# A change to a kernel

A Trainium2 kernel in raw Bass. Each change is traced through the code before it is run; then its result is given, and at the end why.

## The inputs

From the reference program:

~~~python
kernel_name = 'mk_xattn_seq_d2_seqx_r4_9bab84'
~~~

The reference program's inputs, by name, type and shape:

~~~text
x: float32 [8, 256, 256]
ctx_768: float32 [8, 77, 192]
mask_BxS2_if1: int32 [8, 77]
L0_xattn_ln1_g: float32 [4, 256]
L0_xattn_ln1_b: float32 [4, 256]
L0_xattn_w_qkv: float32 [4, 256, 3072]
L0_xattn_w_sa_o: float32 [4, 1024, 256]
L0_xattn_b_sa_o: float32 [4, 256]
L0_xattn_ln2_g: float32 [4, 256]
L0_xattn_ln2_b: float32 [4, 256]
L0_xattn_w_q: float32 [4, 256, 1024]
L0_xattn_w_kv: float32 [4, 192, 2048]
L0_xattn_w_ca_o: float32 [4, 1024, 256]
L0_xattn_b_ca_o: float32 [4, 256]
L0_xattn_ln3_g: float32 [4, 256]
L0_xattn_ln3_b: float32 [4, 256]
L0_xattn_w_ff1: float32 [4, 256, 1024]
L0_xattn_b_ff1: float32 [4, 1024]
L0_xattn_w_ff2: float32 [4, 1024, 256]
L0_xattn_b_ff2: float32 [4, 256]
L1_xattn_Wq: float32 [256, 2048]
L1_xattn_Wk: float32 [192, 2048]
L1_xattn_Wv: float32 [192, 2048]
L1_xattn_Wo: float32 [2048, 256]
L1_xattn_gamma: float32 [256]
L1_xattn_beta: float32 [256]
~~~

## The kernel

This version passes the check below. Parts that the changes do not touch are left out, as marked.

~~~python
from contextlib import ExitStack
import concourse.bass as bass
from concourse import mybir
F32 = mybir.dt.float32
F32R = mybir.dt.float32r
I32 = mybir.dt.int32
ALU = mybir.AluOpType
ACT = mybir.ActivationFunctionType
AX = mybir.AxisListType
P = 128
L = 4
B = 8
S = 256
C = 256
H = 16
D = 64
KC = 77
KP = 78
HF = 8
EPS = 1e-5
SCALE = D ** -0.5
SCALE_F = 256 ** -0.5
NPAIR = H // 2
CH = 1024
NA_LOW, NB, NC, NA_HIGH = 4, 8, 4, 4
PER_LAYER = NA_LOW + NB + NC + NA_HIGH
NSTREAM = NA_HIGH + L * PER_LAYER
NCHUNK = NSTREAM + 12
# ... lines 29 to 38 stand in the diff
LAYER_VUSES = (A_VUSES + B_VUSES) * B
O_AT = 0
QK_AT = [4 * CH, 6 * CH, 7 * CH, 2 * CH]
V_AT = [5 * CH, 5 * CH + 512, 3 * CH, 3 * CH + 512]
LOW_ORDER = [0, 3, 2, 1]
def build(nc, x, ctx_t, mask, wts, par, rows, rows_f, out):
    with ExitStack() as ctx:
        def sb(name, shape, dt=F32):
            return ctx.enter_context(nc.sbuf_tensor(name, shape, dt))
        def sem(name):
            return ctx.enter_context(nc.semaphore(name))
# ... lines 50 to 56 left out
        prob = sb("prob", [P, 2, 512])
        with nc.sbuf_tensor("landed", [P, 6 * CH], F32) as landed:
            pass
        qkh, qkl = sb("qkh", [P, 2, 512], F32R), sb("qkl", [P, 2, 512], F32R)
        vhl = sb("vhl", [P, 2, 2, 4, 128], F32R)
        pth, ptl = sb("pth", [P, 2, 512], F32R), sb("ptl", [P, 2, 512], F32R)
        part = sb("part", [P, S])
# ... lines 64 to 69 stand in the diff
        ident = sb("ident", [P, P])
        stats = sb("stats", [P, 2, 6])
        mv = sb("mv", [P, 2, 2])
# ... lines 73 to 78 left out
        nmax = sb("nmax", [P, 2, 4])
        nbias = sb("nbias", [P, 2, 4])
        psums = sb("psums", [P, 2, 4])
        rsum = sb("rsum", [P, 2, 4])
        sc = [ctx.enter_context(nc.psum_tensor(f"sc{i}", [P, 512], F32)) for i in range(2)]
        pt = [ctx.enter_context(nc.psum_tensor(f"pt{i}", [P, 512], F32)) for i in range(2)]
        pv = [ctx.enter_context(nc.psum_tensor(f"pv{i}", [P, 512], F32)) for i in range(2)]
        pj = ctx.enter_context(nc.psum_tensor("pj", [P, 512], F32))
        po = ctx.enter_context(nc.psum_tensor("po", [P, 512], F32))
        def f(ap):
            return ap.bitcast(F32)
        x_in = sem("x_in")
        par_in = sem("par_in")
        pn_in = sem("pn_in")
        x_rest = sem("x_rest")
# ... lines 94 to 96 left out
        w_lo = sem("w_lo")
        setup_g = sem("setup_g")
        setup_v = sem("setup_v")
# ... lines 100 to 108 left out
        pj_full = sem("pj_full")
        pj_hi = sem("pj_hi")
        pj_free = sem("pj_free")
# ... lines 112 to 123 stand in the diff
        a_tp = sem("a_tp")
        a_ph = sem("a_ph")
        a_pl = sem("a_pl")
        a_pv = sem("a_pv")
        a_pc = sem("a_pc")
        a_ot = sem("a_ot")
        a_oh = sem("a_oh")
        a_ol = sem("a_ol")
        a_op = sem("a_op")
# ... lines 133 to 139 stand in the diff
        b_tp = sem("b_tp")
        b_ph = sem("b_ph")
        b_pl = sem("b_pl")
        b_pv = sem("b_pv")
        b_pc = sem("b_pc")
        b_ot = sem("b_ot")
        b_oh = sem("b_oh")
        b_ol = sem("b_ol")
# ... lines 148 to 184 left out
        GIVEN = 1
# ... lines 186 to 188 left out
        def mm3(pe, o, w, m, start, stop, lint=False):
            (wh, wl), (mh, ml) = w, m
            pe.matmul(o, wh, mh, start=start, stop=False, skip_group_check=lint)
            pe.matmul(o, wh, ml, start=False, stop=False, skip_group_check=lint)
            return pe.matmul(o, wl, mh, start=False, stop=stop, skip_group_check=lint)
# ... lines 194 to 201 left out
        W0, W1 = (w0h, w0l), (w1h, w1l)
        def following(b, mode):
            return 0 if mode == "last" else b + 1
# ... lines 205 to 227 left out
        def ln_stats(dve, b, n):
            for q in range(2):
                last = dve.bn_stats(stats[:, q, :], xs(b)[:, q, :])
            last.then_inc(ln_st, 1)
            dve.wait_ge(ln_st, n + 1)
            dve.memset(pace[:, :], 0.0)
            for q in range(2):
                last = dve.bn_aggr(mv[:, q, :], stats[:, q, :])
            last.then_inc(ln_mv, 1)
# ... lines 237 to 241 left out
        def ln_apply(dve, b, n):
            dve.wait_ge(ln_rs, n + 1)
            dve.wait_ge(ln_hT, n + GIVEN)
            for q in range(2):
                last = dve.tensor_scalar(norm[:, q, :], xs(b)[:, q, :], mv[:, q, 0:1], rstd[:, q:q + 1],
                                         ALU.subtract, ALU.mult)
            last.then_inc(ln_nm, 1)
        def ln_turn(pe, use, n, bank=pj, full=pj_full, free=pj_free):
            pe.wait_ge(ln_nm, n + 1)
            pe.wait_ge(free, use - 1 + GIVEN)
            for c in range(2):
                for q in range(2):
                    last = pe.transpose(bank[:, c * S + q * P:c * S + (q + 1) * P],
                                        norm[:, q, c * P:(c + 1) * P], ident[:, :])
            last.then_inc(full, 1)
        def ln_raw(dve, st, use, bank=pj, full=pj_full, hi=pj_hi, free=pj_free):
            dve.wait_ge(full, use)
            gb = pk[:, (st - 1) * 4:st * 4] if st else pn[:, :]
            for c in range(2):
                dve.tensor_scalar(htr[:, c, :], bank[:, c * S:(c + 1) * S], gb[:, c:c + 1],
                                  gb[:, 2 + c:3 + c], ALU.mult, ALU.add).then_inc((hi, free)[c], 1)
        def ln_hi(act, use, free=pj_free):
            act.wait_ge(free, use + GIVEN)
            act.activation(hTh[:, :, :], htr[:, :, :], ACT.Copy).then_inc(ln_hh, 1)
        def ln_lo(dve, n):
            dve.wait_ge(ln_hh, n + 1)
            dve.tensor_tensor(hTl[:, :, :], htr[:, :, :], f(hTh[:, :, :]), ALU.subtract).then_inc(ln_hT, 1)
        def first_dst(k):
            return cols(W0, (4 + k) * CH, (5 + k) * CH)
        def split_half(pool, reg, dst, before, i):
            n, half_ = before + i // 2, i % 2
            if half_ == 0:
                pool.wait_ge(stg_in, (n - 2) * 16)
            src = staged[:, half_ * 512:(half_ + 1) * 512]
            if isinstance(dst, int):
                hi, lo = (w[:, dst + half_ * 512:dst + half_ * 512 + 512] for w in reg)
            else:
                hi, lo = (w[:, bass.ds(dst + half_ * 512, 512)] for w in reg)
            pool.tensor_tensor(hi, src, ones[:, :].to_broadcast([P, 512]), ALU.mult).then_inc(w_hi, 1)
            pool.wait_ge(w_hi, n * 2 + half_ + 1)
# ... lines 282 to 288 stand in the diff
        def low_hi(act, l, i):
            src, (hi, lo) = low_half(i)
            if i % 2 == 0:
                act.wait_ge(stg_in, (l * PER_LAYER + NA_HIGH + i // 2 - 2) * 16)
            act.activation(hi, src, ACT.Copy).then_inc(w_hi, 1)
        def low_lo(pool, l, i):
            src, (hi, lo) = low_half(i)
            pool.wait_ge(w_hi, (l * PER_LAYER + NA_HIGH) * 2 + i + 1)
            last = pool.tensor_tensor(lo, src, f(hi), ALU.subtract)
            if i % 2:
                last.then_inc(w_lo, 1)
        def a_qk_pe(pe, i, use, ln):
            pe.wait_ge(pj_free, use - 1 + GIVEN)
            pe.wait_ge(ln_hT, ln + GIVEN)
            at = QK_AT[i // 2] + (i % 2) * 512
            for qk in range(2):
                for c in range(2):
                    w = at + qk * 256 + c * P
                    last = mm3(pe, pj[:, qk * S:(qk + 1) * S], cols(W0, w, w + P),
                               (hTh[:, c, :], hTl[:, c, :]), c == 0, c == 1)
# ... lines 309 to 319 stand in the diff
            pe.wait_ge(v_free, use - 1 + GIVEN)
            pe.wait_ge(ln_hT, ln + GIVEN)
            for kt in ((0, 1) if tile is None else (tile,)):
                for c in range(2):
                    w = V_AT[i] + c * 256
                    last = mm3(pe, vb[:, kt * 256:(kt + 1) * 256],
                               (hTh[:, c, kt * P:(kt + 1) * P], hTl[:, c, kt * P:(kt + 1) * P]),
                               cols(W0, w, w + 256), c == 0, c == 1)
            last.then_inc(v_full, 1)
# ... lines 329 to 335 left out
        def a_v_act(act, v, use):
            hi, lo, src = v_parts(v)
            act.wait_ge(v_full, use)
            act.activation(hi, src, ACT.Copy).then_inc(v_hi, 1)
        def a_v_dve(dve, v, use):
# ... lines 341 to 392 stand in the diff
                    qs = slice(q * P, (q + 1) * P)
                    w = O_AT + p * 256
# ... lines 395 to 504 stand in the diff
            dve.tensor_tensor(xs(b), po[:, :].rearrange("p (q c) -> p q c", q=2), xs(b), ALU.add)\
                .then_inc(done, 1)
        def add_bias(pool, b, st):
            bias = brow[:, st:st + 1, :].to_broadcast([P, 2, C])
            pool.tensor_tensor(xs(b), xs(b), bias, ALU.add).then_inc(xb, 1)
        def pair_split(pool, out_sem, count_out, hi_sem, lo_sem, count, m):
            pool.wait_ge(out_sem, count_out)
            pool.tensor_tensor(oth[:, m, :], otr[:, m, :], ones[:, :].to_broadcast([P, S]), ALU.mult)\
                .then_inc(hi_sem, 1)
# ... lines 514 to 539 stand in the diff
                add_bias(pool, b, 0)
        BQ, BK, BV, BO = 0, 2 * CH, 4 * CH, 6 * CH
        def ctxs(t, e, b, n):
# ... lines 543 to 547 left out
        def b_qk_pe(pe, i, use, ln, ctx_b):
            pe.wait_ge(pj_free, use - 1 + GIVEN)
            pe.wait_ge(ln_hT, ln + GIVEN)
            for c in range(2):
                w = BQ + i * 256 + c * P
                mm3(pe, pj[:, 0:S], cols(W1, w, w + P), (hTh[:, c, :], hTl[:, c, :]), c == 0, c == 1)
            w = BK + i * 256
            mm3(pe, pj[:, S:S + KP], cols(W1, w, w + P),
                (ctxs(cTh, 0, ctx_b, KP), ctxs(cTl, 0, ctx_b, KP)), True, False)
            last = mm2_rest(pe, pj[:, S:S + KP], cols(W1, w + P, w + 2 * P), (ctxs(cTh, 1, ctx_b, KP), None),
                            True, "moving")
            last.then_inc(pj_full, 1)
# ... lines 560 to 566 stand in the diff
            last.then_inc(pj_hi, 1)
# ... lines 568 to 574 stand in the diff
                                         pj[r, S:S + KP], f(kbk[r, m, j * KP:(j + 1) * KP]), ALU.subtract)
            last.then_inc(pj_free, 1)
        def b_v_pe(pe, i, use):
            pe.wait_ge(v_free, use - 1 + GIVEN)
# ... lines 579 to 582 left out
            last.then_inc(v_full, 1)
        def b_v_act(act, i, use):
            act.wait_ge(v_full, use)
            act.activation(vhl[0:KC, i % 2, 0, :, 0:D], vb[0:KC, 0:256].rearrange("p (h d) -> p h d", h=4),
                           ACT.Copy).then_inc(v_hi, 1)
# ... lines 588 to 592 left out
        def b_slot_pe(pe, a, p, mode, b):
# ... lines 594 to 605 left out
            if new:
# ... lines 607 to 613 left out
                for q in range(2):
                    qs = slice(q * P, (q + 1) * P)
# ... lines 616 to 637 left out
            if old(5) and (new or p - 5 < 0):
# ... lines 639 to 642 left out
                for q in range(2):
                    qs = slice(q * P, (q + 1) * P)
# ... lines 645 to 648 left out
        def b_slot_act(act, a, p, mode):
# ... lines 650 to 657 left out
            if new:
                if not (p == 7 and mode == "last"):
                    if p >= 1 or mode != "first":
                        act.wait_ge(b_sc, a.pairs + p)
# ... lines 662 to 664 left out
            if old(3) and (new or p - 3 < 0):
                act.wait_ge(b_pv, N(3))
                if old(4):
                    act.wait_ge(b_ot, a.pairs2 + (p - 4) * 2 + 2)
                for j in range(2):
                    src, dst = (slice(D, P), slice(0, D)) if j == 0 else (slice(0, D), slice(D, P))
                    last = act.activation(part[dst, :], pv[0][src, j * S:(j + 1) * S], ACT.Copy)
# ... lines 672 to 685 stand in the diff
                if old(3):
                    act.wait_ge(b_pv, N(3))
                b_v_act(act, p // 2, a.vuses + B_V_OF[p // 2])
        def b_slot_dve(dve, a, p, mode, b):
# ... lines 690 to 692 left out
            if old(1) and (new or p - 1 < 0):
                n = (p - 1) % 2
                dve.wait_ge(b_ex, N(1))
                dve.reciprocal(rsum[:, n, :], psums[:, n, :]).then_inc(b_rc, 1)
# ... lines 697 to 700 left out
            if old(2) and (new or p - 2 < 0):
                dve.wait_ge(b_ph, N(2))
                dve.tensor_tensor(ptl[0:KC, m, :], pt[m][0:KC, :], f(pth[0:KC, m, :]), ALU.subtract)\
                    .then_inc(b_pl, 1)
            if new:
# ... lines 706 to 713 stand in the diff
                    ln_lo(dve, a.lns + 1)
            if p == 7 and mode != "last":
                context_to_fixed(dve, b + 1, v_free, a.vuses + B_VUSES + GIVEN)
            if old(3) and (new or p - 3 < 0):
                n = (p - 3) % 2
                dve.wait_ge(b_pc, N(3))
                if old(5):
                    dve.wait_ge(b_ol, N(5))
                for j in range(2):
                    r = slice(D * j, D * j + D)
                    dve.tensor_tensor(otr[r, n, :], pv[0][r, j * S:(j + 1) * S], part[r, :], ALU.add)\
                        .then_inc(b_ot, 1)
# ... lines 726 to 738 left out
        def b_slot_pool(pool, a, p, mode, b, l):
            new, old = mode != "tail", (lambda k: p - k >= 0 or mode != "first")
            N = lambda k: a.pairs + (p - k) + 1
            if old(1) and (new or p - 1 < 0):
                n = (p - 1) % 2
                pool.wait_ge(b_rc, N(1))
                v = prob[:, n, 0:4 * KC].rearrange("p (g k) -> p g k", g=4)
                pool.tensor_tensor(v, v, rsum[:, n, :].unsqueeze(2).to_broadcast([P, 4, KC]), ALU.mult)\
                    .then_inc(b_nm, 1)
            if old(4) and (new or p - 4 < 0):
                if old(6):
                    pool.wait_ge(b_op, N(6))
                pair_split(pool, b_ot, a.pairs2 + (p - 4) * 2 + 2, b_oh, b_ol, N(4), p % 2)
            if new and p in (0, 4):
                split_half(pool, W0, b * CH, l * PER_LAYER + b + NA_HIGH + NA_LOW + NB, p // 4)
            if new and p == 2:
                ln_rstd(pool, a.lns + 1)
            if new and p == 5:
                pool.wait_ge(ln_nm, a.lns + 1)
# ... lines 758 to 762 left out
        def c_slot_pe(pe, a, m, mode):
# ... lines 764 to 779 left out
            if new:
                pe.wait_ge(ln_hT, a.lns + 1 + GIVEN)
# ... lines 782 to 789 left out
                project()
            if new and m == 4:
                ln_turn(pe, a.uses + 1, a.lns + 1)
# ... lines 793 to 806 stand in the diff
                ln_hi(act, a.uses + 1)
            if m >= 4 or mode != "first":
# ... lines 809 to 842 left out
        def run(eng, stage, l, bar, pre, slot, slots, tails):
            def at(b):
                return At(eng, l, b, stage)
# ... lines 846 to 866 left out
        MB = brow[:, :, :].rearrange("p m n -> p (m n)")[:, 0:B * KC]
# ... lines 868 to 929 left out
            def turn(t):
                pe.wait_ge(f_xc, t + 1)
                for c in range(2):
                    for q in range(2):
                        last = pe.transpose(pj[:, c * S + q * P:c * S + (q + 1) * P],
                                            norm[:, q, c * P:(c + 1) * P], ident[:, :])
                last.then_inc(f_tt, 1)
# ... lines 937 to 1063 left out
        def final_dve(dve):
# ... lines 1065 to 1089 left out
            def slot(t, b4, k, mode):
                new, old = mode != "tail", (lambda j: k - j >= 0 or mode != "first")
                N = lambda j: t * 4 + (k - j) + 1
                if old(1) and (new or k < 1):
# ... lines 1094 to 1097 left out
                    hi, lo = vo_dst((k - 1) % 4)
# ... lines 1099 to 1104 left out
                if new:
# ... lines 1106 to 1110 left out
                    bias = MB[:, span(t * KC, KC)].unsqueeze(1).to_broadcast([P, 4, KC])
# ... lines 1112 to 1171 left out
        def _(sp):
# ... lines 1173 to 1183 left out
            sp.dma_start(staged[:, :], wts[NA_HIGH, :, :]).then_inc(stg_in, 16)
            with sp.Fori(NA_HIGH + 1, NSTREAM) as k:
                sp.wait_ge(w_lo, k)
# ... lines 1187 to 1193 left out
        def _(pe):
            pe.wait_ge(setup_g, 2)
            ln_turn(pe, 1, 0, vb, v_full, v_free)
# ... lines 1197 to 1211 stand in the diff
            layers(pe, body)
            final_pe(pe)
        @block.scalar
        def _(act):
            def params(l):
                act.dma_start(pk[:, :], par[bass.ds(l, 1), :, 4:20].rearrange("o p n -> p (o n)"))\
                    .then_inc(par_in, 16)
                act.dma_start(brow[:, :, :], rows[bass.ds(l, 1), :, :].rearrange("o r c -> (o r c)")
                              .partition_broadcast(P).rearrange("p (r c) -> p r c", r=3))\
                    .then_inc(par_in, 16)
            act.dma_start(pn[:, :], par[0, :, 0:4]).then_inc(pn_in, 16)
            for k in (1, 2, 3):
                act.wait_ge(first_in[k - 1], 16)
                if k == 1:
                    act.wait_ge(w_hi, 2)
                act.activation(first_dst(k)[0], landing[(None, 6, 7, 0)[k]], ACT.Copy).then_inc(w_hi, 2)
# ... lines 1228 to 1239 stand in the diff
                run(act, 1, l, 3 * l + 2, pre_b, lambda a, p, mode, b: b_slot_act(act, a, p, mode), NPAIR, 3)
                run(act, 2, l, 3 * l + 3, lambda a: None,
                    lambda a, m, mode, b: c_slot_act(act, a, m, mode), 8, 2)
# ... lines 1243 to 1245 left out
        def _(dve):
            dve.sem_inc(pj_free, GIVEN)
            dve.sem_inc(v_free, GIVEN)
            dve.sem_inc(ln_hT, GIVEN)
# ... lines 1250 to 1257 stand in the diff
            dve.tensor_copy(hi, staged[:, :]).then_inc(w_hi, 2)
            dve.wait_ge(w_hi, 2)
            dve.tensor_tensor(lo, staged[:, :], f(hi), ALU.subtract).then_inc(w_lo, 1)
# ... lines 1261 to 1263 left out
            ln_lo(dve, 0)
            dve.wait_ge(w_hi, 4)
            dve.tensor_tensor(first_dst(1)[1], landing[6], f(first_dst(1)[0]), ALU.subtract).then_inc(w_lo, 1)
# ... lines 1267 to 1273 stand in the diff
                    lambda a, m, mode, b: c_slot_dve(dve, a, m, mode, b), 8, 4)
            layers(dve, body)
            final_dve(dve)
        @block.gpsimd
        def _(pool):
            pool.memset(ident[:, :], 0.0).then_inc(setup_g, 1)
            pool.wait_ge(setup_g, 1)
            pool.affine_select(out=ident[:, :], in_=ident[:, :], compare_op=ALU.not_equal, fill=1.0, base=0,
                               pattern=[[-1, P]], channel_multiplier=1).then_inc(setup_g, 1)
# ... lines 1283 to 1286 left out
            last.then_inc(setup_g, 1)
            pool.wait_ge(setup_g, 3)
            for e, raw in enumerate((ctx_raw0, ctx_raw1)):
                last = pool.tensor_tensor(cTl[:, e, :], raw, f(cTh[:, e, :]), ALU.subtract)
            last.then_inc(setup_g, 1)
            pool.wait_ge(w_lo, 2)
            for k in (2, 3):
                pool.wait_ge(w_hi, 2 * k + 2)
                hi, lo = first_dst(k)
# ... lines 1296 to 1302 stand in the diff
                    lambda a, m, mode, b: c_slot_pool(pool, a, m, mode, b), 8, 0)
            layers(pool, body)
            final_pool(pool)
# ... lines 1306 to 1378 left out
~~~

## The check

Each version is built for the chip and then run in the instruction-level simulator with its race detector on. The run must end, and the outputs must be finite and agree with the reference within bounds. A version can fail by a data race, a semaphore race, a deadlock, NaN or inf, wrong values, a read of memory that it has not written, or a refusal by the build. The simulator fills memory that was never written with NaN and refuses most reads of bytes that still belong to an earlier tile. The race detector takes semaphore waits and drains, with what follows from them, as order. Queue order serves between TensorE's matmuls and transposes, except in the row-tile case below; on another engine it does not order a compute instruction's write after an earlier compute instruction's read, whatever the distance. It also counts as data races, when nothing orders them, two engines on one PSUM bank and 32-partition quadrant, reads included; two matmuls from different row tiles of one tiling mode into one bank and quadrant; and two Pool instructions in which different Q7 cores both read or both write the same 16 partitions, the cores being counted from each operand's start partition. A wait on an engine's compute instruction covers its earlier compute instructions. Most reads of SBUF or PSUM bytes last written under another tensor's name are refused, padding included.

## Change 1, to the kernel above

~~~diff
--- before.py
+++ after.py
@@ -29,10 +29,10 @@
 CW = B * KP
 QK_USES = NPAIR * B
 LAYER_USES = 2 * QK_USES + B
-A_V = {1: (0, 1), 3: (1, 0), 5: (1, 1), 7: (2, 0), 9: (2, 1), 11: (3, None), 15: (0, 0)}
-A_LN = 8
-A_VNTH = {h: n + 1 for n, h in enumerate(sorted([*A_V, A_LN]))}
-A_V_DONE = [A_VNTH[1], A_VNTH[5], A_VNTH[9], A_VNTH[11]]
+A_V = {0: (0, 1), 1: (1, 0), 2: (1, 1), 3: (2, 0), 4: (2, 1), 5: (3, None), 7: (0, 0)}
+A_VNTH = {0: 1, 1: 2, 2: 3, 3: 4, 4: 5, 5: 7, 7: 8}
+A_LN, A_LN_USE = 5, 6
+A_V_DONE = [1, 3, 5, 7]
 A_VUSES = 8
 B_VUSES = 5
 B_V_OF = [1, 2, 3, 5]
@@ -64,6 +64,7 @@
         otr = sb("otr", [P, 2, S])
         oth, otl = sb("oth", [P, 2, S], F32R), sb("otl", [P, 2, S], F32R)
         cTh, cTl = sb("cTh", [P, 2, CW], F32R), sb("cTl", [P, 2, CW], F32R)
+        kbk = sb("kbk", [P, 2, 4 * KP], F32R)
         brow = sb("brow", [P, 3, C])
         pk = sb("pk", [P, 16])
         pn = sb("pn", [P, 4])
@@ -112,12 +113,10 @@
         v_full = sem("v_full")
         v_hi = sem("v_hi")
         v_free = sem("v_free")
-        zeroed = sem("zeroed")
         ctx_in = sem("ctx_in")
         ctx_b = sem("ctx_b")
         a_sc = sem("a_sc")
         a_mx = sem("a_mx")
-        a_nb = sem("a_nb")
         a_ex = sem("a_ex")
         a_rc = sem("a_rc")
         a_nm = sem("a_nm")
@@ -133,7 +132,6 @@
         a_xr = sem("a_xr")
         b_sc = sem("b_sc")
         b_mx = sem("b_mx")
-        b_nb = sem("b_nb")
         b_ex = sem("b_ex")
         b_rc = sem("b_rc")
         b_nm = sem("b_nm")
@@ -282,7 +280,7 @@
             last = pool.tensor_tensor(lo, src, f(hi), ALU.subtract)
             if half_:
                 last.then_inc(w_lo, 1)
-        LOW_SLOT = {0: 0, 1: 1, 3: 2, 4: 3, 6: 4, 7: 5, 9: 6, 10: 7}
+        LOW_SLOT = {0: (0, 1), 1: (2, 3), 3: (4, 5), 5: (6, 7)}
         def low_half(i):
             at = LOW_ORDER[i // 2] * CH + i % 2 * 512
             return staged[:, i % 2 * 512:i % 2 * 512 + 512], cols(W0, at, at + 512)
@@ -309,11 +307,14 @@
             last.then_inc(pj_full, 1)
         def a_qk_act(act, i, use):
             act.wait_ge(pj_full, use)
-            act.activation(qkh[:, i % 2, :], pj[:, :], ACT.Copy).then_inc(pj_hi, 1)
+            act.activation(qkh[:, i % 2, 0:S], pj[:, 0:S], ACT.Copy, scale=SCALE)
+            act.activation(qkh[:, i % 2, S:2 * S], pj[:, S:2 * S], ACT.Copy).then_inc(pj_hi, 1)
         def a_qk_dve(dve, i, use):
             dve.wait_ge(pj_hi, use)
-            dve.tensor_tensor(qkl[:, i % 2, :], pj[:, :], f(qkh[:, i % 2, :]), ALU.subtract).then_inc(pj_free, 1)
-        kbk = vhl[:, :, 1, :, :].rearrange("p m h d -> p m (h d)")
+            dve.scalar_tensor_tensor(qkl[:, i % 2, 0:S], pj[:, 0:S], SCALE, f(qkh[:, i % 2, 0:S]),
+                                     ALU.mult, ALU.subtract)
+            dve.tensor_tensor(qkl[:, i % 2, S:2 * S], pj[:, S:2 * S], f(qkh[:, i % 2, S:2 * S]), ALU.subtract)\
+                .then_inc(pj_free, 1)
         vb = pv[1]
         def a_v_pe(pe, v, use, ln):
             i, tile = v
@@ -341,52 +342,61 @@
             hi, lo, src = v_parts(v)
             dve.wait_ge(v_hi, use)
             dve.tensor_tensor(lo, src, f(hi), ALU.subtract).then_inc(v_free, 1)
-        def a_slot_pe(pe, a, h, mode):
-            new, old = mode != "tail", (lambda k: h - k >= 0 or mode != "first")
-            N = lambda k: a.heads + (h - k) + 1
-            if old(2) and (new or h - 2 < 0):
-                m = h % 2
-                pe.wait_ge(a_nm, N(2))
-                if old(4):
-                    pe.wait_ge(a_pl, N(4))
+        def a_slot_pe(pe, a, s, mode):
+            new, old = mode != "tail", (lambda k: s - k >= 0 or mode != "first")
+            at = lambda k: old(k) and (new or s - k < 0)
+            N = lambda k, j: a.heads + (s - k) * 2 + j + 1
+            def out_of(k, j):
+                p = (s - k) % NPAIR
+                pe.wait_ge(a_pl, N(k, j))
+                pe.wait_ge(v_free, a.vuses + A_V_DONE[p // 2] - (A_VUSES if s < k else 0) + GIVEN)
+                if old(k + 1):
+                    pe.wait_ge(a_ot, N(k + 1, j))
+                o = pv[0][:, j * S:(j + 1) * S]
+                for kt in range(2):
+                    v = vhl[:, (p // 2) % 2, kt, (p % 2) * 2 + j, :]
+                    pe.matmul(o, v, pth[:, j, kt * S:(kt + 1) * S], start=kt == 0, stop=False)
+                    last = pe.matmul(o, v, ptl[:, j, kt * S:(kt + 1) * S], start=False, stop=kt == 1)
+                last.then_inc(a_pv, 1)
+            def turn(j):
+                pe.wait_ge(a_nm, N(1, j))
+                if old(2):
+                    pe.wait_ge(a_pl, N(2, j))
                 for kt in range(2):
                     for q in range(2):
-                        last = pe.transpose(pt[m][:, kt * S + q * P:kt * S + (q + 1) * P],
-                                            prob[:, m, q * S + kt * P:q * S + (kt + 1) * P], ident[:, :])
+                        last = pe.transpose(pt[j][:, kt * S + q * P:kt * S + (q + 1) * P],
+                                            prob[:, j, q * S + kt * P:q * S + (kt + 1) * P], ident[:, :])
                 last.then_inc(a_tp, 1)
+            if at(2):
+                out_of(2, 1)
             if new:
-                p, j = h // 2, h % 2
-                pe.wait_ge(pj_free, a.uses + p + GIVEN)
-                if old(2):
-                    pe.wait_ge(a_ex, N(2))
-                r = slice(D * j, D * j + D)
+                pe.wait_ge(pj_free, a.uses + s + GIVEN)
+                if old(1):
+                    pe.wait_ge(a_ex, N(1, 1))
                 for q in range(2):
-                    qs = slice(q * P, (q + 1) * P)
-                    last = mm3(pe, sc[h % 2][:, q * S:(q + 1) * S],
-                               (qkh[r, p % 2, qs], qkl[r, p % 2, qs]),
-                               (qkh[r, p % 2, S:2 * S], qkl[r, p % 2, S:2 * S]), True, True)
-                last.then_inc(a_sc, 1)
-            if old(3) and (new or h - 3 < 0):
-                hh = (h - 3) % H
-                m = hh % 2
-                pe.wait_ge(a_pl, N(3))
-                pe.wait_ge(v_free, a.vuses + A_V_DONE[hh // 4] - (A_VUSES if h < 3 else 0) + GIVEN)
-                if old(4):
-                    pe.wait_ge(a_ot, N(4))
-                for kt in range(2):
-                    v = vhl[:, (hh // 4) % 2, kt, hh % 4, :]
-                    pe.matmul(pv[0][:, 0:S], v, pth[:, m, kt * S:(kt + 1) * S], start=kt == 0, stop=False)
-                    last = pe.matmul(pv[0][:, 0:S], v, ptl[:, m, kt * S:(kt + 1) * S], start=False,
-                                     stop=kt == 1)
-                last.then_inc(a_pv, 1)
-            if new and h == A_LN:
-                ln_turn(pe, a.vuses + A_VNTH[h], a.lns + 1, vb, v_full, v_free)
-            if new and h % 2 == 0 and not (h == 14 and mode == "last"):
-                p = h // 2
-                a_qk_pe(pe, (p + 1) % NPAIR, a.uses + p + 1, a.lns + (2 if h == 14 else 1))
-            if h % 2 == 1 and old(7) and (new or h - 7 < 0):
-                p = ((h - 7) // 2) % NPAIR
-                pe.wait_ge(a_ol, a.pairs + (h - 7) // 2 + 1)
+                    qs, ks = slice(q * P, (q + 1) * P), slice(S, 2 * S)
+                    for n, (w, m) in enumerate(((qkh, qkh), (qkl, qkh), (qkh, qkl))):
+                        for j in range(2):
+                            r = slice(D * j, D * j + D)
+                            last = pe.matmul(sc[j][:, q * S:(q + 1) * S], w[r, s % 2, qs], m[r, s % 2, ks],
+                                             start=n == 0, stop=n == 2)
+                            if q == 1 and n == 2:
+                                last.then_inc(a_sc, 1)
+            if at(1):
+                turn(0)
+            if new and s == A_LN:
+                ln_turn(pe, a.vuses + A_LN_USE, a.lns + 1, vb, v_full, v_free)
+            if mode == "last" and s == 7:
+                pe.wait_ge(w_lo, a.l * PER_LAYER + NA_HIGH + NA_LOW + 3)
+                pe.wait_ge(setup_g, 5)
+                b_qk_pe(pe, 0, a.uses + NPAIR, a.lns + 2, 0)
+            elif new:
+                a_qk_pe(pe, (s + 1) % NPAIR, a.uses + s + 1, a.lns + (2 if s == 7 else 1))
+            if at(1):
+                turn(1)
+            if at(3):
+                p = (s - 3) % NPAIR
+                pe.wait_ge(a_ol, a.pairs + (s - 3) + 1)
                 if p == 0 and mode != "first":
                     pe.wait_ge(a_xr, a.t)
                 for q in range(2):
@@ -395,110 +405,122 @@
                     last = mm3(pe, po[:, q * C:(q + 1) * C], (oth[:, p % 2, qs], otl[:, p % 2, qs]),
                                cols(W0, w, w + 256), p == 0 and q == 0, p == NPAIR - 1, lint=True)
                 last.then_inc(a_op, 1)
-            if mode == "last" and h == 15:
-                pe.wait_ge(w_lo, a.l * PER_LAYER + NA_HIGH + NA_LOW + 3)
-                pe.wait_ge(setup_g, 5)
-                b_qk_pe(pe, 0, a.uses + NPAIR, a.lns + 2, 0)
-            elif new and h in A_V:
-                a_v_pe(pe, A_V[h], a.vuses + A_VNTH[h], a.lns + (2 if h == 15 else 1))
-        def a_slot_act(act, a, h, mode):
-            new, old = mode != "tail", (lambda k: h - k >= 0 or mode != "first")
-            N = lambda k: a.heads + (h - k) + 1
-            if old(2) and (new or h - 2 < 0):
-                m = h % 2
-                act.wait_ge(a_tp, N(2))
-                if old(4):
-                    act.wait_ge(a_pv, N(4))
-                act.activation(pth[:, m, :], pt[m][:, :], ACT.Copy).then_inc(a_ph, 1)
-            if old(3) and (new or h - 3 < 0):
-                j = (h - 3) % 2
-                act.wait_ge(a_pv, N(3))
-                if old(4):
-                    act.wait_ge(a_ot, N(4))
+            if new and s in A_V and not (s == 7 and mode == "last"):
+                a_v_pe(pe, A_V[s], a.vuses + A_VNTH[s], a.lns + (2 if s == 7 else 1))
+            if at(1):
+                out_of(1, 0)
+        def a_slot_act(act, a, s, mode):
+            new, old = mode != "tail", (lambda k: s - k >= 0 or mode != "first")
+            at = lambda k: old(k) and (new or s - k < 0)
+            N = lambda k, j: a.heads + (s - k) * 2 + j + 1
+            def hi(j):
+                act.wait_ge(a_tp, N(1, j))
+                if old(2):
+                    act.wait_ge(a_pv, N(2, j))
+                act.activation(pth[:, j, :], pt[j][:, :], ACT.Copy).then_inc(a_ph, 1)
+            def halves_meet(k, j):
+                act.wait_ge(a_pv, N(k, j))
+                if old(k + 1):
+                    act.wait_ge(a_ot, N(k + 1, j))
                 src, dst = (slice(D, P), slice(0, D)) if j == 0 else (slice(0, D), slice(D, P))
-                act.activation(part[dst, :], pv[0][src, 0:S], ACT.Copy).then_inc(a_pc, 1)
-            if mode == "tail" and h == 0:
-                act.wait_ge(zeroed, a.l * 2 + 1)
-                act.wait_ge(a_sc, a.heads)
-                b_qk_act(act, 0, a.uses)
+                act.activation(part[dst, :], pv[0][src, j * S:(j + 1) * S], ACT.Copy).then_inc(a_pc, 1)
+            def exp(j):
+                act.wait_ge(a_mx, N(0, j))
+                if old(1):
+                    act.wait_ge(a_tp, N(1, j))
+                for q in range(2):
+                    last = act.activation(prob[:, j, q * S:(q + 1) * S], sc[j][:, q * S:(q + 1) * S], ACT.Exp,
+                                          bias=nmax[:, j, q:q + 1], accum_out=psums[:, j, q:q + 1])
+                last.then_inc(a_ex, 1)
+            if at(1):
+                hi(0)
             if new:
-                m = h % 2
-                act.wait_ge(a_nb, N(0))
+                exp(0)
+            if at(2):
+                halves_meet(2, 1)
+            if at(1):
+                hi(1)
+            if mode == "last" and s == 7:
+                act.wait_ge(a_sc, a.heads + 2 * s)
+                b_qk_act(act, 0, a.uses + NPAIR)
+            elif new:
+                if old(1):
+                    act.wait_ge(a_sc, a.heads + 2 * s)
+                a_qk_act(act, (s + 1) % NPAIR, a.uses + s + 1)
+            if new and s == 6:
+                ln_hi(act, a.vuses + A_LN_USE, v_free)
+            if new:
+                exp(1)
+            if new and s in A_V and not (s == 7 and mode == "last"):
                 if old(2):
-                    act.wait_ge(a_tp, N(2))
-                for q in range(2):
-                    last = act.activation(prob[:, m, q * S:(q + 1) * S], sc[m][:, q * S:(q + 1) * S], ACT.Exp,
-                                          bias=nbias[:, m, q:q + 1], scale=SCALE,
-                                          accum_out=psums[:, m, q:q + 1])
-                last.then_inc(a_ex, 1)
-                if h % 2 == 0 and not (h == 14 and mode == "last"):
-                    if h >= 1 or mode != "first":
-                        act.wait_ge(a_sc, a.heads + h)
-                    a_qk_act(act, (h // 2 + 1) % NPAIR, a.uses + h // 2 + 1)
-                if h in A_V and not (h == 15 and mode == "last"):
-                    if h > 3 or mode != "first":
-                        act.wait_ge(a_pv, a.heads + h - 3)
-                    a_v_act(act, A_V[h], a.vuses + A_VNTH[h])
-                if h == 13:
-                    ln_hi(act, a.vuses + A_VNTH[A_LN], v_free)
-                if mode == "first" and h in LOW_SLOT:
-                    low_hi(act, a.l, LOW_SLOT[h])
-        def a_slot_dve(dve, a, h, mode, b):
-            new, old = mode != "tail", (lambda k: h - k >= 0 or mode != "first")
-            N = lambda k: a.heads + (h - k) + 1
-            m = h % 2
-            if old(1) and (new or h - 1 < 0):
-                n = (h - 1) % 2
-                dve.wait_ge(a_ex, N(1))
-                dve.reciprocal(rsum[:, n, 0:2], psums[:, n, 0:2]).then_inc(a_rc, 1)
-            if new and h == 0:
-                a_v_dve(dve, A_V[15], a.vuses)
-            if new and h % 2 == 1 and not (h == 15 and mode == "last"):
-                a_qk_dve(dve, ((h + 1) // 2) % NPAIR, a.uses + (h + 1) // 2)
-            if new and h - 1 in A_V:
-                a_v_dve(dve, A_V[h - 1], a.vuses + A_VNTH[h - 1])
-            if new and h == 14:
-                ln_lo(dve, a.lns + 1)
-            if h == 6 and mode != "first":
+                    act.wait_ge(a_pv, N(2, 1))
+                a_v_act(act, A_V[s], a.vuses + A_VNTH[s])
+            if at(1):
+                halves_meet(1, 0)
+            if mode == "first" and s in LOW_SLOT:
+                for i in LOW_SLOT[s]:
+                    low_hi(act, a.l, i)
+        def a_slot_dve(dve, a, s, mode, b):
+            new, old = mode != "tail", (lambda k: s - k >= 0 or mode != "first")
+            at = lambda k: old(k) and (new or s - k < 0)
+            N = lambda k, j: a.heads + (s - k) * 2 + j + 1
+            def top(j):
+                dve.wait_ge(a_sc, N(0, j))
+                dve.tensor_reduce(nmax[:, j, 0:2], sc[j][:, :].rearrange("p (q k) -> p q k", q=2), AX.X, ALU.max,
+                                  negate=True).then_inc(a_mx, 1)
+            def inverse(j):
+                dve.wait_ge(a_ex, N(0, j))
+                dve.reciprocal(rsum[:, j, 0:2], psums[:, j, 0:2]).then_inc(a_rc, 1)
+            def lo(j):
+                dve.wait_ge(a_ph, N(1, j))
+                dve.tensor_tensor(ptl[:, j, :], pt[j][:, :], f(pth[:, j, :]), ALU.subtract).then_inc(a_pl, 1)
+            def add(k, j):
+                p = (s - k) % NPAIR
+                dve.wait_ge(a_pc, N(k, j))
+                if old(k + 2):
+                    dve.wait_ge(a_ol, a.pairs + (s - k) - 1)
+                r = slice(D * j, D * j + D)
+                dve.tensor_tensor(otr[r, p % 2, :], pv[0][r, j * S:(j + 1) * S], part[r, :], ALU.add)\
+                    .then_inc(a_ot, 1)
+            if new and s == 0 and mode == "first":
+                a_v_dve(dve, A_V[7], a.vuses)
+            if new:
+                top(0)
+                top(1)
+            if at(1):
+                lo(0)
+            if s == 3 and mode != "first":
                 residual(dve, a_op, a.pairs, a_xr, b - 1, a.biases)
             if new:
-                dve.wait_ge(a_sc, N(0))
-                dve.tensor_reduce(nmax[:, m, 0:2], sc[m][:, :].rearrange("p (q k) -> p q k", q=2), AX.X, ALU.max,
-                                  negate=True).then_inc(a_mx, 1)
-                dve.wait_ge(a_mx, N(0))
-                dve.tensor_scalar(nbias[:, m, 0:2], nmax[:, m, 0:2], SCALE, None, ALU.mult)\
-                    .then_inc(a_nb, 1)
-            if old(2) and (new or h - 2 < 0):
-                dve.wait_ge(a_ph, N(2))
-                dve.tensor_tensor(ptl[:, m, :], pt[m][:, :], f(pth[:, m, :]), ALU.subtract)\
-                    .then_inc(a_pl, 1)
-            if old(3) and (new or h - 3 < 0):
-                hh = (h - 3) % H
-                p, j = hh // 2, hh % 2
-                dve.wait_ge(a_pc, N(3))
-                if j == 0 and old(7):
-                    dve.wait_ge(a_ol, a.pairs + (h - 3) // 2 - 1)
-                r = slice(D * j, D * j + D)
-                dve.tensor_tensor(otr[r, p % 2, :], pv[0][r, 0:S], part[r, :], ALU.add).then_inc(a_ot, 1)
-            if mode == "tail" and h == 0:
-                dve.wait_ge(a_pv, a.heads - 4)
-                dve.memset(f(kbk[:, 0, 0:4 * KP]), 0.0).then_inc(zeroed, 1)
-                b_qk_dve(dve, 0, a.uses)
-            if mode == "tail" and h == 1:
+                inverse(0)
+            if at(2):
+                add(2, 1)
+            if new and s == A_LN:
+                ln_raw(dve, 1 if mode == "last" else 0, a.vuses + A_LN_USE, vb, v_full, v_hi, v_free)
+            if at(1):
+                lo(1)
+            if mode == "last" and s == 7:
+                b_qk_dve(dve, 0, a.uses + NPAIR)
+            elif new:
+                a_qk_dve(dve, (s + 1) % NPAIR, a.uses + s + 1)
+            if mode == "first" and s == 2:
+                dve.wait_ge(x_rest, 16)
+                dve.wait_ge(par_in, a.l * 32 + 32)
+            if new and s == 2:
+                ln_stats(dve, following(b, mode), a.lns + 1)
+            if new and s == 3:
+                ln_apply(dve, following(b, mode), a.lns + 1)
+            if new and s in A_V and not (s == 7 and mode == "last"):
+                a_v_dve(dve, A_V[s], a.vuses + A_VNTH[s])
+            if new:
+                inverse(1)
+            if new and s == 6:
+                ln_lo(dve, a.lns + 1)
+            if at(1):
+                add(1, 0)
+            if mode == "tail" and s == 1:
                 dve.wait_ge(setup_g, 5)
                 context_to_fixed(dve, 0, a_sc, a.heads)
-            if mode == "tail" and h == 3:
-                dve.wait_ge(a_pv, a.heads)
-                dve.memset(f(kbk[:, 1, 0:4 * KP]), 0.0).then_inc(zeroed, 1)
-            if mode == "first" and h == 5:
-                dve.wait_ge(x_rest, 16)
-                dve.wait_ge(par_in, a.l * 32 + 32)
-            if new and h == 5:
-                ln_stats(dve, following(b, mode), a.lns + 1)
-            if new and h == 7:
-                ln_apply(dve, following(b, mode), a.lns + 1)
-            if new and h == A_LN:
-                ln_raw(dve, 1 if mode == "last" else 0, a.vuses + A_VNTH[A_LN], vb, v_full, v_hi, v_free)
         def residual(dve, full, count, done, b, xbs):
             dve.wait_ge(full, count)
             dve.wait_ge(xb, xbs)
@@ -514,26 +536,32 @@
             pool.wait_ge(hi_sem, count)
             pool.tensor_tensor(otl[:, m, :], otr[:, m, :], f(oth[:, m, :]), ALU.subtract)\
                 .then_inc(lo_sem, 1)
-        def a_slot_pool(pool, a, h, mode, b, l):
-            new, old = mode != "tail", (lambda k: h - k >= 0 or mode != "first")
-            N = lambda k: a.heads + (h - k) + 1
-            if old(1) and (new or h - 1 < 0):
-                v = prob[:, (h - 1) % 2, :].rearrange("p (q k) -> p q k", q=2)
-                pool.wait_ge(a_rc, N(1))
-                pool.tensor_tensor(v, v, rsum[:, (h - 1) % 2, 0:2].unsqueeze(2).to_broadcast([P, 2, S]),
+        def a_slot_pool(pool, a, s, mode, b, l):
+            new, old = mode != "tail", (lambda k: s - k >= 0 or mode != "first")
+            at = lambda k: old(k) and (new or s - k < 0)
+            N = lambda k, j: a.heads + (s - k) * 2 + j + 1
+            def over_sum(j):
+                v = prob[:, j, :].rearrange("p (q k) -> p q k", q=2)
+                pool.wait_ge(a_rc, N(0, j))
+                pool.tensor_tensor(v, v, rsum[:, j, 0:2].unsqueeze(2).to_broadcast([P, 2, S]),
                                    ALU.mult).then_inc(a_nm, 1)
-            if h % 2 == 1 and old(5) and (new or h - 5 < 0):
-                g = a.pairs + (h - 5) // 2
-                if old(9):
+            if mode == "first" and s - 1 in LOW_SLOT:
+                for i in LOW_SLOT[s - 1]:
+                    low_lo(pool, l, i)
+            if new:
+                over_sum(0)
+            if at(2):
+                g = a.pairs + (s - 2)
+                if old(4):
                     pool.wait_ge(a_op, g - 1)
-                pair_split(pool, a_ot, N(4), a_oh, a_ol, g + 1, ((h - 5) // 2) % 2)
-            if mode == "first" and h - 1 in LOW_SLOT:
-                low_lo(pool, l, LOW_SLOT[h - 1])
-            if new and h == 6:
+                pair_split(pool, a_ot, N(2, 1), a_oh, a_ol, g + 1, s % 2)
+            if new:
+                over_sum(1)
+            if new and s == 2:
                 ln_rstd(pool, a.lns + 1)
-            if new and h in (12, 14):
-                split_half(pool, W1, b * CH, l * PER_LAYER + b + NA_HIGH + NA_LOW, h // 14)
-            if new and h == 8:
+            if new and s in (6, 7):
+                split_half(pool, W1, b * CH, l * PER_LAYER + b + NA_HIGH + NA_LOW, s - 6)
+            if new and s == 4:
                 if mode == "first":
                     pool.wait_ge(par_in, a.l * 32 + 32)
                 pool.wait_ge(ln_nm, a.lns + 1)
@@ -560,7 +588,7 @@
         def b_qk_act(act, i, use):
             act.wait_ge(pj_full, use)
             m = i % 2
-            act.activation(qkh[:, m, 0:S], pj[:, 0:S], ACT.Copy)
+            act.activation(qkh[:, m, 0:S], pj[:, 0:S], ACT.Copy, scale=SCALE)
             for j in range(2):
                 r = slice(D * j, D * j + D)
                 last = act.activation(kbk[r, m, j * KP:(j + 1) * KP], pj[r, S:S + KP], ACT.Copy)
@@ -568,7 +596,7 @@
         def b_qk_dve(dve, i, use):
             dve.wait_ge(pj_hi, use)
             m = i % 2
-            dve.tensor_tensor(qkl[:, m, 0:S], pj[:, 0:S], f(qkh[:, m, 0:S]), ALU.subtract)
+            dve.scalar_tensor_tensor(qkl[:, m, 0:S], pj[:, 0:S], SCALE, f(qkh[:, m, 0:S]), ALU.mult, ALU.subtract)
             for j in range(2):
                 r = slice(D * j, D * j + D)
                 last = dve.tensor_tensor(kbk[r, m, 2 * KP + j * KP:2 * KP + (j + 1) * KP],
@@ -672,14 +700,14 @@
                 last.then_inc(b_pc, 1)
             if new:
                 m = p % 2
-                act.wait_ge(b_nb, N(0))
+                act.wait_ge(b_mx, N(0))
                 if old(2):
                     act.wait_ge(b_tp, N(2))
                 for k in range(4):
                     q, j = k // 2, k % 2
                     last = act.activation(prob[:, m, k * KC:(k + 1) * KC],
                                           sc[m][:, q * 2 * KP + j * KP:q * 2 * KP + j * KP + KC], ACT.Exp,
-                                          bias=nbias[:, m, k:k + 1], scale=SCALE,
+                                          bias=nmax[:, m, k:k + 1],
                                           accum_out=psums[:, m, k:k + 1])
                 last.then_inc(b_ex, 1)
             if new and p % 2 == 0:
@@ -706,8 +734,6 @@
                 dve.wait_ge(b_sc, N(0))
                 dve.tensor_reduce(nmax[:, m, :], sc[m][:, 0:4 * KP].rearrange("p (g k) -> p g k", g=4)[:, :, 0:KC],
                                   AX.X, ALU.max, negate=True).then_inc(b_mx, 1)
-                dve.wait_ge(b_mx, N(0))
-                dve.tensor_scalar(nbias[:, m, :], nmax[:, m, :], SCALE, None, ALU.mult).then_inc(b_nb, 1)
                 if not (p == 7 and mode == "last"):
                     b_qk_dve(dve, (p + 1) % NPAIR, a.uses + p + 1)
                 if p == 6:
@@ -793,14 +819,14 @@
             if mode == "tail" and m == 0:
                 a_qk_pe(pe, 0, a.uses + 1, a.lns + 1)
             if mode == "tail" and m == 1:
-                a_v_pe(pe, A_V[15], a.vuses, a.lns + 1)
+                a_v_pe(pe, A_V[7], a.vuses, a.lns + 1)
         def c_slot_act(act, a, m, mode):
             N = lambda k: a.pairs + (m - k) + 1
             if mode == "tail":
                 if m == 0:
                     a_qk_act(act, 0, a.uses + 1)
                 else:
-                    a_v_act(act, A_V[15], a.vuses)
+                    a_v_act(act, A_V[7], a.vuses)
                 return
             act.wait_ge(c_f1, N(0))
             if m == 7:
@@ -1197,15 +1223,15 @@
             pe.wait_ge(w_lo, 1)
             a_qk_pe(pe, 0, 1, 1)
             pe.wait_ge(w_lo, 2)
-            a_v_pe(pe, A_V[15], 2, 1)
+            a_v_pe(pe, A_V[7], 2, 1)
             def body(l):
-                def a_slot(a, h, mode, b):
+                def a_slot(a, s, mode, b):
                     if mode == "first":
-                        need = {2: 3, 6: 4, 7: NA_HIGH + 2, 10: NA_HIGH + 3, 15: NA_HIGH + 4}
-                        if h in need:
-                            pe.wait_ge(w_lo, l * PER_LAYER + need[h])
-                    a_slot_pe(pe, a, h, mode)
-                run(pe, 0, l, 3 * l + 1, lambda a: None, a_slot, H, 6)
+                        need = {1: 3, 3: NA_HIGH + 2, 5: NA_HIGH + 3, 7: NA_HIGH + 4}
+                        if s in need:
+                            pe.wait_ge(w_lo, l * PER_LAYER + need[s])
+                    a_slot_pe(pe, a, s, mode)
+                run(pe, 0, l, 3 * l + 1, lambda a: None, a_slot, NPAIR, 3)
                 run(pe, 1, l, 3 * l + 2, lambda a: None, lambda a, p, mode, b: b_slot_pe(pe, a, p, mode, b), NPAIR, 5)
                 run(pe, 2, l, 3 * l + 3, lambda a: None,
                     lambda a, m, mode, b: c_slot_pe(pe, a, m, mode), 8, 3)
@@ -1228,12 +1254,12 @@
                 if k == 1:
                     ln_hi(act, 1, v_free)
             a_qk_act(act, 0, 1)
-            a_v_act(act, A_V[15], 2)
+            a_v_act(act, A_V[7], 2)
             act.wait_ge(setup_g, 4)
             act.activation(cTh[64:P, 1, :], f(cTl[64:P, 1, :]), ACT.Copy).then_inc(setup_g, 1)
             def body(l):
                 params(l)
-                run(act, 0, l, 3 * l + 1, lambda a: None, lambda a, h, mode, b: a_slot_act(act, a, h, mode), H, 3)
+                run(act, 0, l, 3 * l + 1, lambda a: None, lambda a, s, mode, b: a_slot_act(act, a, s, mode), NPAIR, 2)
                 def pre_b(a):
                     act.dma_start(pn[:, :], par[bass.ds(l + 1, 1), :, 0:4].rearrange("o p n -> p (o n)"))\
                         .then_inc(pn_in, 16)
@@ -1250,8 +1276,9 @@
             dve.memset(half[:, :], -0.5).then_inc(setup_v, 1)
             dve.memset(ones[:, :], 1.0).then_inc(setup_v, 1)
             dve.memset(eps[:, :], EPS).then_inc(setup_v, 1)
+            dve.memset(f(kbk[:, :, :]), 0.0).then_inc(setup_v, 1)
             dve.wait_ge(x_in, 16)
-            dve.wait_ge(setup_v, 3)
+            dve.wait_ge(setup_v, 4)
             ln_stats(dve, 0, 0)
             dve.wait_ge(stg_in, 16)
             hi, lo = first_dst(0)
@@ -1267,7 +1294,7 @@
             a_qk_dve(dve, 0, 1)
             def body(l):
                 run(dve, 0, l, 3 * l + 1, lambda a: None,
-                    lambda a, h, mode, b: a_slot_dve(dve, a, h, mode, b), H, 7)
+                    lambda a, s, mode, b: a_slot_dve(dve, a, s, mode, b), NPAIR, 4)
                 run(dve, 1, l, 3 * l + 2, lambda a: None,
                     lambda a, p, mode, b: b_slot_dve(dve, a, p, mode, b), NPAIR, 6)
                 run(dve, 2, l, 3 * l + 3, lambda a: None,
@@ -1296,7 +1323,7 @@
                 pool.tensor_tensor(lo, landing[(None, 6, 7, 0)[k]], f(hi), ALU.subtract).then_inc(w_lo, 1)
             def body(l):
                 run(pool, 0, l, 3 * l + 1, lambda a: None,
-                    lambda a, h, mode, b: a_slot_pool(pool, a, h, mode, b, l), H, 4)
+                    lambda a, s, mode, b: a_slot_pool(pool, a, s, mode, b, l), NPAIR, 2)
                 run(pool, 1, l, 3 * l + 2, lambda a: None,
                     lambda a, p, mode, b: b_slot_pool(pool, a, p, mode, b, l), NPAIR, 4)
                 run(pool, 2, l, 3 * l + 3, lambda a: None,
~~~

### Trace

1. Hunks in order.
- A_V, A_VNTH, A_LN, A_LN_USE, A_V_DONE: V schedule rekeyed from 16 heads to 8 pair slots.
- kbk: its own SBUF tensor, 2·312·4 = 2496 B per partition. It was a view of vhl.
- Semaphores zeroed, a_nb, b_nb removed.
- LOW_SLOT: two halves per slot.
- a_qk_act, a_qk_dve, b_qk_act, b_qk_dve: SCALE folded into q, in qkh and qkl.
- a_slot_pe/act/dve/pool: one slot per pair. Banks sc[0], sc[1], pt[0], pt[1]; pv[0] split into columns 0:S (j=0) and S:2S (j=1). Semaphores a_sc, a_mx, a_ex, a_rc, a_nm, a_tp, a_ph, a_pl, a_pv, a_pc, a_ot, a_oh, a_ol, a_op.
- Stage B exp: waits b_mx, bias nmax.
- Stage C: A_V[15] becomes A_V[7]. need, slot counts, tails and setup_v change.

2. V numbering. Slots 0..5 and 7 give uses 1,2,3,4,5,7,8, with LN at use 6. The tile pairs: (0,0) is carried over from before, (0,1) is use 1, (1,·) uses 2 and 3, (2,·) uses 4 and 5, (3,None) use 7. That matches `A_V_DONE = [1, 3, 5, 7]` and A_VUSES = 8.

3. Scale. qkh = round(SCALE·q), and qkl = `pj*SCALE - qkh` by scalar_tensor_tensor, with one PSUM tensor input and one SBUF input. VectorE permits one PSUM tensor input. Scores come out scaled, nmax = −max of scaled scores, and exp has no scale. Stage B makes the same substitution, and its wait on b_mx covers nmax directly. The arithmetic agrees.

4. kbk. Are its off-diagonal blocks written first? `dve.memset(f(kbk[:, :, :]), 0.0).then_inc(setup_v, 1)` precedes everything. Later b_qk writes touch only rows r with their own j columns, so the zeros persist. DVE waits `setup_v, 4`, and PE reads kbk only after pj_free increments that DVE posts later. The total SBUF sum cannot be formed, since declarations are left out.

5. Scores. j=0 uses rows 0..63 into sc[0], j=1 uses rows 64..127 into sc[1]: different row tiles, different banks. In each bank q=0 finishes its three matmuls before q=1 starts. a_sc rises first for j=0, then for j=1. Overwriting sc waits `a_ex, N(1, 1)`, and exp(1) follows exp(0) on ACT, so both banks' readers are covered, with a_mx behind them. Nothing is open here.

6. qkh reuse. At slot s the split for pair s+1 overwrites slot (s+1)%2, last read by scores of s−1. ACT waits `a_sc, a.heads + 2*s`, which is exactly both heads of s−1. DVE's qkl write follows pj_hi. Covered.

7. Progress, slot 3. PE out_of(2,1) needs a_pl from lo(1) of slot 2. Scores need the slot 2 exp and pj_free. turn(0) and turn(1) need Pool's slot 2 over_sum. ACT hi(0) then feeds DVE lo(0), and out_of(1,0) comes at the end. Pool's pair_split needs a_ot N(2,1), given by DVE add(2,1) in the same slot after ACT halves_meet(2,1), which needs out_of(2,1) at the head of PE's slot. The chain moves. LN: statistics in slot 2, rstd on Pool in slot 2, apply in slot 3, turn in slot 5, ln_raw in slot 5, and ln_hi in slot 6 after pj_full for pair 7, so hTh's last reader is done. No cycle appears.

8. pv[0] now holds two heads in one bank. Does each PE write there wait for readers of the other half? Number the heads 2p+j. Adds run in order: add(2,1) and then add(1,0) in each slot, so a_ot after head n is n+1.
Take mode "first", heads base 0. Slot 1 ends with PE out_of(1,0), head 0, columns 0:256, a_pv = 1. Its readers are:
- ACT in slot 1, `halves_meet(1, 0)`, reading pv[0][64:128, 0:S];
- DVE in slot 1, `add(1, 0)`, reading pv[0][0:64, 0:S], giving a_ot = 1.

PE slot 2 then starts with out_of(2,1), head 1, columns 256:512, all 128 partitions. Its waits are `a_pl, N(2, 1)` = 2, v_free ≥ vuses + 1 + GIVEN, and, only if old(3), a_ot. In this mode old(3) is false at s=2, so a_ot is not waited at all.

9. Could a_pl ≥ 2 imply those reads are over? a_pl = 2 comes from DVE `lo(1)` in slot 1. On DVE, lo(1) stands before a_qk_dve, a_v_dve, inverse(1) and then `add(1, 0)`. On ACT, lo(1) needs only a_ph = 2 from hi(1), which stands before exp(1) and halves_meet(1,0). So both reads of head 0 lie after the instruction that is waited for. v_free = vuses + 1 + GIVEN comes from use 1, DVE slot 0, even earlier. PE itself has nothing between out_of(1,0) of slot 1 and this call. No edge exists.

10. Middle trip, slot 5. out_of(2,1) writes head 7 and waits `a_ot, N(3, 1)` = 2·2+2 = 6, meaning head 5's add is done. Head 6 (columns 0:S, written last by PE in slot 4) needs a_ot ≥ 7. That value is never asked for before the write. The wait protects the same columns (head 5), not the other half of the bank.

11. The reverse direction: out_of(1,0) of slot 5 writes head 8 and waits a_ot ≥ N(2,0) = 7, a_pl ≥ 9 from lo(0) of slot 5. DVE `add(2, 1)` for head 7 comes after lo(0) and inverse(0), posting a_ot = 8. `ln_turn`, in slot 5, waits v_free 5 uses; a_v_pe waits v_free of use 6, posted by ln_raw, which does follow add(2,1). So slot 5 happens to be ordered through v_free. In slot 2, a_v_pe waits only for use 2 of slot 1, and pj_free only for slot 1, so head 2's write is free against the reads of head 1 there.

12. Is this a fault when columns are disjoint? The Trainium skill's "PSUM — Partial Sum Buffer" page says a TensorE write and a ScalarE or VectorE access to one bank and quadrant collide even at different addresses. One 2 KiB bank holds all 512 columns, and the check counts it as a race. ACT halves_meet(1,0) against DVE add(2,1), both in partitions 64..127, is similar: ACT waits only a_ot N(2,0).

13. Remaining places. part halves use separate partitions, with the same j guarded by a_ot. prob[:, j] is overwritten after a_tp N(1,j). pth waits a_pv N(2,j). otr parity p%2 with a_ol s−3 covers pair s−4. w_lo needs 3 at slot 1 and NA_HIGH+2 at slot 3 for O columns: consistent in count.

14. Weighing. Values, progress and operand legality trace clean. Unordered access to bank pv[0] between PE writes of head 2p+1 and ACT/DVE reads of head 2p is present from slot 2 of the first batch, and no printed wait closes it. The forecast is a data race, a PSUM bank conflict on pv[0].

Verdict before the run: it fails with a data race (chance of passing: 4 in 100).

### Result

The version failed with a data race.

~~~text
PsumBankConflict: PSUM bank conflict (core 0): PE WRITE(pv0) and the earlier Activation READ(pv0) both use PSUM bank 4, partitions 64-95, and nothing orders them: the earlier instruction is Activation instruction #30 and engine PE is only synchronized with Activation instructions through #24.
Prior Instruction I-5042 : ACT Activation wait:S[a_pv]>=R[Activation_tmp_4983] out=[dt.float32@part_set:[[256, 64], [1, 256]]] in=[dt.float32@pv0_set+32768:[[512, 64], [1, 256]], 0, 1, 0] func=ActivationFunctionType.Copy  update:S[a_pc]++1
Current Instruction I-270 :  PE Matmult wait:S[v_free]>=R[PE_tmp_252] out=[dt.float32@pv0_set+256:[[512, 128], [1, 256]]] in=[dt.float32r@pth_set+512:[[1024, 128], [1, 256]], dt.float32r@vhl_set+128:[[2048, 128], [1, 128]]] start_tensor_calc=True stop_tensor_calc=False tile_size=(128, 128) tile_position=(0, 0) 
~~~

## Trying a fix

Steps 8 to 11 found this. Matmult I-270, writing `pv0_set+256`, is `out_of(2, 1)`; Activation I-5042 (#30), reading pv0 from partition 64, is `halves_meet(1, 0)`. PE is synchronized through #24 only. Each write needs `a_ot` of the immediately preceding head, in both directions.

~~~diff
--- before.py
+++ after.py
@@ -351,6 +351,6 @@
                 pe.wait_ge(a_pl, N(k, j))
                 pe.wait_ge(v_free, a.vuses + A_V_DONE[p // 2] - (A_VUSES if s < k else 0) + GIVEN)
-                if old(k + 1):
-                    pe.wait_ge(a_ot, N(k + 1, j))
+                if j == 1 or old(k + 1):
+                    pe.wait_ge(a_ot, N(k, j) - 1)
                 o = pv[0][:, j * S:(j + 1) * S]
                 for kt in range(2):
~~~

`N(k, j) - 1` makes head n wait for head n-1's add, which follows its ACT copy through `a_pc`; ACT's next read then follows through `a_pv`. Only head 0 of the first batch skips the wait. Deadlock is the new risk, but `add(1, 0)` closes the previous DVE slot and `add(2, 1)` needs only the PE write at the slot's head. No count or space changes. A hidden fault in left-out lines is the main remaining risk. Chance of passing: 82 in 100.

The patched version passed the check.

The run confirms that the `a_ot` wait on the preceding head removes the reported race; the patched version was not run on a chip. The patch cures the fault and keeps both halves of the bank and the pair slots. It gives up the overlap of a PE write with the preceding head's reads. The forecast's "needs only the PE write at the slot's head" is false: `add(2, 1)` also waits for `a_ol` where `old(k + 2)` holds, and follows `inverse(0)`, which waits for `exp(0)`.

## Why change 1 failed

The deciding rule, one PSUM bank and quadrant for one engine at a time, is in the message and in the Trainium skill's "PSUM — Partial Sum Buffer". By that page disjoint columns still raise PSUM_COLLISION and spoil reads, so a chip would be harmed where the accesses overlap. Before the change all heads in `a_slot_pe` used `pv[0][:, 0:S]`, and `pe.wait_ge(a_ot, N(4))` asked for the previous head's add, so one wait guarded both the columns and the bank.

The trace in hindsight. The trace's forecast was right. Steps 8 and 9 decided it: they named the reported pair, the skipped `a_ot` wait and the `a_pl` edge that stops at `hi(1)`. The recounts of heads 6, 7 and 8 in steps 10 and 11 hold.

Step 4 is false in "precedes everything": the `kbk` memset follows those of `half`, `ones` and `eps`, which does no damage. Step 13 is false in "NA_HIGH+2 at slot 3 for O columns": O for pair 0 lies in chunk 0, the first of `LOW_ORDER`, so `NA_HIGH+1` suffices, and the second is chunk 3, where `V_AT[2]` lies.

Step 12's second race, ACT against DVE, is not in the message. The patched version closes it too: head 2p is not written before head 2p−1's add, because `N(1, 0) - 1` equals `N(2, 1)`.

To carry over. When two results that used the same columns are put in separate halves of one PSUM bank, check that each write is still ordered after the readers of the other half in the 32-partition quadrants that it writes, first trip included.
